# A change to a kernel

A Trainium2 kernel in raw Bass. Each change is traced through the code before it is run; then its result is given, and at the end why.

## The inputs

The reference program's inputs, by name, type and shape:

~~~text
x: float32 [4, 512, 512]
ctx_1024: float32 [4, 512, 256]
g_xattn: float32 [2]
g_ffn: float32 [2]
L0_xattn_in_proj_w: float32 [512, 256]
L0_xattn_conv_w: float32 [512, 4]
L0_xattn_conv_b: float32 [512]
L0_xattn_x_proj_w: float32 [48, 512]
L0_xattn_dt_proj_w: float32 [512, 16]
L0_xattn_dt_proj_b: float32 [512]
L0_xattn_A_log: float32 [512, 16]
L0_xattn_D: float32 [512]
L0_ffn_gate_weight: float32 [16, 512]
L0_ffn_expert_bias: float32 [16]
L0_ffn_gate_proj: float32 [16, 256, 512]
L0_ffn_up_proj: float32 [16, 256, 512]
L0_ffn_down_proj: float32 [16, 512, 256]
L0_ffn_shared_gate: float32 [256, 512]
L0_ffn_shared_up: float32 [256, 512]
L0_ffn_shared_down: float32 [512, 256]
L1_xattn_in_proj_w: float32 [512, 256]
L1_xattn_conv_w: float32 [512, 1, 4]
L1_xattn_conv_b: float32 [512]
L1_xattn_x_proj_w: float32 [48, 512]
L1_xattn_dt_proj_w: float32 [512, 16]
L1_xattn_dt_proj_b: float32 [512]
L1_xattn_A_log: float32 [512, 16]
L1_xattn_D: float32 [512]
L1_ffn_base_w: float32 [512, 512]
L1_ffn_base_b: float32 [512]
L1_ffn_router_w: float32 [8, 512]
L1_ffn_router_b: float32 [8]
L1_ffn_lora_A: float32 [8, 512, 16]
L1_ffn_lora_B: float32 [8, 16, 512]
~~~

## The kernel

This version passes the check below. Parts that the changes do not touch are left out, as marked.

~~~python
from contextlib import ExitStack
import concourse.bass as bass
from concourse import mybir
F32 = mybir.dt.float32
I32 = mybir.dt.int32
U32 = mybir.dt.uint32
ALU = mybir.AluOpType
ACT = mybir.ActivationFunctionType
AX = mybir.AxisListType
P = 128
NB, L, D = 4, 512, 512
DM, NS, DR, DC = 256, 16, 16, 4
ET, QT, KC = D // P, L // P, DM // P
NT = NB * QT
NE, TOPK, NGRP, GKEEP, SCALING = 16, 4, 4, 2, 2.5
GSZ = NE // NGRP
INNER = 256
IT = INNER // P
TILE = 256
RT = TILE // P
CHUNKS = (NB * L * TOPK + NE * (P - 1)) // P
FULL, HALF = 32, 15
NTILE = FULL + HALF
WGU = ET * INNER
WPK = 2 * WGU + IT * D
E1, RANK1, LSCALE = 8, 16, 2.0
MR = E1 * RANK1 + E1
EPS = 1e-5
# ... lines 29 to 39 left out
BLOCKS = [1 if k else RT for k in KINDS]
DONE = [sum(BLOCKS[:j]) for j in range(NTILE + 1)]
NCH = RT * FULL + HALF
PAIRS = TOPK * NT
PPR = 8
# ... lines 45 to 48 left out
def build(nc, t):
    with ExitStack() as ctx:
        def sb(name, shape, dt=F32):
            return ctx.enter_context(nc.sbuf_tensor(name, shape, dt))
        def sem(name):
            return ctx.enter_context(nc.semaphore(name))
        X = sb("x_res", [P, NT, D])
        Y = sb("y_scan", [P, NB, ET, L])
        DEL = sb("delta", [P, 2, ET, L])
        DU = sb("du", [P, 2, ET, L])
        DA = sb("decay", [P, 2, 2, L])
        W = sb("state", [P, 4, 2, L])
        BC = sb("bc_rows", [P, 4, 2, L])
        SW = sb("softplus_tmp", [P, ET, L])
        ZS = sb("z_gate", [P, QT, D])
        YSB = sb("expert_out", [P, RT, D])
        HB = sb("hidden", [P, 2, 2 * TILE])
        MW = sb("expert_w", [P, 2, WPK])
        CTX = sb("ctx_t", [P, KC, L])
        INW = sb("in_w", [P, KC, D])
        XPW = sb("xproj_w", [P, 2, ET, DR + 2 * NS])
        DTW = sb("dt_w", [DR + 2 * NS, D])
        CH = sb("chan", [P, 2, ET, CHC])
        AN = sb("neg_a", [P, 2, ET, NS])
        XDBL = sb("x_dbl", [DR + 2 * NS, L])
        ID = sb("ident", [P, P])
# ... lines 75 to 81 left out
        MV = sb("mean_var", [P, QT, 2])
        RS = sb("rstd", [P, QT])
        NBI = sb("neg_mean_rstd", [P, QT])
        RK = sb("rank", [P, NT, NE])
        CW = sb("route_w", [P, NT, NE])
        SEL = sb("selected", [P, NT, NE])
        SM = sb("small", [P, 8, QT * NE])
        SLU = sb("slots", [P, TOPK, NT], U32)
        CWK = sb("slot_w", [P, TOPK, NT])
        TE = sb("tile_expert", [P, NTILE], I32)
        def flat(ap):
            return ap.rearrange("p a b -> p (a b)")
        ST = SM[:, 7, 0:QT * 6].rearrange("p (q s) -> p q s", s=6)
        XN, XNT = Y[:, 2], Y[:, 3]
        T1, T2 = flat(ZS[:, 0:2]), flat(ZS[:, 2:4])
        IDX = SEL[:, :, :].rearrange("p t e -> p (t e)")[:, 0:NCH].bitcast(I32)
        FREE = MW[:, 1, 4 * L:]
        COUNT1 = FREE[:, 0:P]
        ROWID, NROWID, NROW1 = FREE[:, P:P + NT], FREE[:, P + NT:P + 2 * NT], FREE[:, P + 2 * NT:P + 2 * NT + PAIRS]
        CHUNK1 = SM[:, 5, 0:PAIRS]
        TAPS = [flat(YSB[:, :, :])[:, i * P:(i + 1) * P] for i in range(RT * D // P)]
        TAPS += [FREE[:, 2 * P + i * P:3 * P + i * P] for i in range(ET * (DC - 1) - len(TAPS))]
        ROWHOT = [v.rearrange("p (c r) -> p c r", r=P) for v in (flat(XN[:, 0:2]), flat(XN[:, 2:4]), T1)]
        CHUNKHOT = [v.rearrange("p (t k j) -> p t k j", k=TOPK, j=NCH) for v in (
# ... lines 106 to 114 stand in the diff
        BB = SW[:, 0, :]
        DAS = [DA[:, 0], DA[:, 1]] + [
            MW[:, 1, a * 2 * L:(a + 1) * 2 * L].rearrange("p (m n) -> p m n", m=2) for a in range(2)]
        XN1, XNT1 = [DEL[:, 0], DEL[:, 1]], [DU[:, 0], DU[:, 1]]
        MID, MIDT = BC[:, 0, 0:1].rearrange("p a (q n) -> p (a q) n", q=QT), BC[:, 1, 0]
# ... lines 120 to 123 left out
        MIDL = [bank[:, 0:2 * MR].rearrange("p (q m) -> p q m", m=MR) for bank in (PRE[0], AUX[0])]
        XT = PS[:, 0:2].rearrange("p a (k r) -> p a k r", k=ET // 2)
        bc_d = nc.dram_tensor("bc_d", (STAGES, 2 * NS, L), F32, kind="Internal").ap()
        xn_d = nc.dram_tensor("xn_d", (NB * L, D), F32, kind="Internal").ap()
        ys_d = nc.dram_tensor("ys_d", (NCH * P, D), F32, kind="Internal").ap()
        ys_c = ys_d.rearrange("(c p) n -> p c n", p=P)
# ... lines 130 to 132 left out
        ld_chan, ld_proj, ld_small, ld_shared = sem("ld_chan"), sem("ld_proj"), sem("ld_small"), sem("ld_shared")
        ld_x = [sem(f"ld_x{b}") for b in range(NB)]
        ld_inw, ld_dtw, ld_ffn1 = sem("ld_inw"), sem("ld_dtw"), sem("ld_ffn1")
        ctx_in, bc_stored = sem("ctx_in"), sem("bc_stored")
        bc_in = [sem(f"bc_in{u}") for u in range(BODY)]
        xn_stored = sem("xn_stored")
        xs_in = [sem(f"xs_in{i}") for i in range(2)]
        tw_in = [sem(f"tw_in{i}") for i in range(2)]
        ys_stored, out_stored = sem("ys_stored"), sem("out_stored")
        gathered = [sem(f"gathered{q}") for q in range(QT)]
        masks, zeroed, a_ready, tg_ready, counts = sem("masks"), sem("zeroed"), sem("a_ready"), sem("tg_ready"), sem("counts")
        inproj_done, tap_first, conv_step, u_ready = sem("inproj_done"), sem("tap_first"), sem("conv_step"), sem("u_ready")
        taps_ready, conv_done = sem("taps_ready"), sem("conv_done")
        xproj_done, xdbl_ready, dt_done, dt_read = sem("xproj_done"), sem("xdbl_ready"), sem("dt_done"), sem("dt_read")
        e_ready, w1_ready, corr_ready, ln_ready = sem("e_ready"), sem("w1_ready"), sem("corr_ready"), sem("ln_ready")
        relu_added, bias_ready, bias_added = sem("relu_added"), sem("bias_ready"), sem("bias_added")
        delta_ready, seed_ready, du_ready = sem("delta_ready"), sem("seed_ready"), sem("du_ready")
        da_ready, mulb_done, scan_done = sem("da_ready"), sem("mulb_done"), sem("scan_done")
        mulc_done, w_free, y_half, y4_ready = sem("mulc_done"), sem("w_free"), sem("y_half"), sem("y4_ready")
        var_ready, std_step, std_ready, zn_ready, zs_ready = sem("var_ready"), sem("std_step"), sem("std_ready"), sem("zn_ready"), sem("zs_ready")
        yg_done, yt_done, xacc = sem("yg_done"), sem("yt_done"), sem("xacc")
        xn_ready, xnt_done, xnt_ready = sem("xn_ready"), sem("xnt_done"), sem("xnt_ready")
        router_done, sc_ready, ranked = sem("router_done"), sem("sc_ready"), sem("ranked")
        counted, counts_read, slots_ready = sem("counted"), sem("counts_read"), sem("slots_ready")
        split_ready, placed, rowhot, chunkhot = sem("split_ready"), sem("placed"), sem("rowhot"), sem("chunkhot")
        indexed, index_ready = sem("indexed"), sem("index_ready")
        shgu_done, shsil_ready, shh_ready, shdown_done, shacc = (
            sem("shgu_done"), sem("shsil_ready"), sem("shh_ready"), sem("shdown_done"), sem("shacc"))
        xt_done, xst_ready, gu_done, sil_ready, h_ready = (
            sem("xt_done"), sem("xst_ready"), sem("gu_done"), sem("sil_ready"), sem("h_ready"))
        hg_ready, y_done, yev, dve_step = sem("hg_ready"), sem("y_done"), sem("yev"), sem("dve_step")
        combined, exp_ready, shift_ready = sem("combined"), sem("exp_ready"), sem("shift_ready")
        mid_done, midg_ready, midt_done, midt_ready, ffn_done, x_final = (
            sem("mid_done"), sem("midg_ready"), sem("midt_done"), sem("midt_ready"), sem("ffn_done"), sem("x_final"))
# ... lines 167 to 170 left out
        def rows_of(j):
            if j % 2 == 0:
                return ZS[:, 0:RT]
            return Y[:, 3, 0:RT] if j < SWAP else CTX[:, :, :]
# ... lines 175 to 181 left out
        def rows_in(j):
            return 16 * sum(BLOCKS[i] for i in range(j % 2, j + 1, 2))
        def convs(s):
            return 3 * ET * (s - FIRST_B) if s else 0
        def lay(s):
# ... lines 187 to 192 stand in the diff
            if s < FIRST_B:
                k = i * HPT + c
                return k % NS, k // NS, k % BODY
            return i * BODY + c // 2, c % 2, c // 2
        def row_loads(s, i, c):
# ... lines 198 to 206 left out
        def _(sp):
            def load_ctx(s):
# ... lines 209 to 211 left out
                sp.dma_start(CTX[:, :, :], t["ctxT"].rearrange("(k p) n -> p k n", p=P)[:, :, b * L:(b + 1) * L]
                             ).then_inc(ctx_in, 16)
            def load_layer_in(layer):
                if layer:
                    sp.wait_ge(inproj_done, ET * NB)
                sp.dma_start(INW[:, :, :], t[f"in_wT{layer}"].rearrange("(k p) n -> p k n", p=P)).then_inc(ld_inw, 16)
# ... lines 218 to 221 left out
            def load_rows(s, n, u):
                src = bc_d[s].rearrange("(c n) l -> n c l", c=2)[n:n + 1, :, :]
                sp.dma_start(BC[:, u, :, :], src.rearrange("a c l -> (a c) l").partition_broadcast(P)
# ... lines 225 to 234 left out
            def load_tile_w(j, slot):
                if j >= 2:
                    sp.wait_ge(y_done, DONE[j - 1])
                at = expert_at(j)
# ... lines 239 to 241 left out
            def store_tile(j):
                sp.wait_ge(yev, DONE[j + 1])
                at, n = chunk_of(j), BLOCKS[j]
                sp.dma_start(ys_c[:, at:at + n, :], YSB[:, 0:n, :]).then_inc(ys_stored, 16)
# ... lines 246 to 256 left out
            for b in range(NB):
                sp.dma_start(X[:, b * QT:(b + 1) * QT, :], x_t[b]).then_inc(ld_x[b], 16)
            sp.dma_start(MW[:, 0, :], t["moe_w"][NE]).then_inc(ld_shared, 16)
            load_ctx(1)
            for s in range(NB):
# ... lines 262 to 270 left out
                if s:
                    sp.wait_ge(xn_ready, QT * s)
                    sp.dma_start(xn_t[s - 1], XN).then_inc(xn_stored, 16)
            sp.wait_ge(bc_stored, 16 * FIRST_B)
            for k in range(HS):
# ... lines 276 to 278 left out
                if k == 2 * HPT - 1:
                    sp.wait_ge(xn_ready, QT * NB)
# ... lines 281 to 311 left out
            sp.wait_ge(y_done, DONE[NTILE])
            for i in range(2):
                sp.wait_ge(tw_in[i], 16 * ((NTILE - i) // 2))
# ... lines 315 to 319 left out
            for b in range(NB - 1):
                sp.wait_ge(x_final, QT * (b + 1))
                sp.dma_start(out_t[b], X[:, b * QT:(b + 1) * QT, :]).then_inc(out_stored, 16)
            for q in range(QT):
                sp.wait_ge(x_final, QT * (NB - 1) + q + 1)
                sp.dma_start(out_t[NB - 1][:, q, :], X[:, (NB - 1) * QT + q, :]).then_inc(out_stored, 16)
            sp.wait_ge(out_stored, 16 * (NB - 1 + QT))
        @block.gpsimd
        def _(pool):
# ... lines 329 to 337 left out
            nc.gpsimd.affine_select(out=TRI[:, :, :], in_=TRI[:, :, :], compare_op=ALU.is_gt, fill=0.0, base=0,
                                    pattern=[[1, NE], [-1, NE]], channel_multiplier=0).then_inc(masks, 1)
            def mul_c(s, i, c):
# ... lines 341 to 346 left out
                nc.gpsimd.tensor_tensor(W[:, c % 4], W[:, c % 4], bcast2(BC[:, u, 1, :]), ALU.mult).then_inc(mulc_done, 1)
# ... lines 348 to 351 left out
            def gather_rows(j):
# ... lines 353 to 356 left out
                for r in range(BLOCKS[j]):
                    at = chunk_of(j) + r
                    nc.gpsimd.indirect_dma_start(
                        out=rows_of(j)[:, r, :], out_offset=None, in_=xn_d,
                        in_offset=bass.IndirectOffsetOnAxis(ap=IDX[:, at:at + 1], axis=0)).then_inc(xs_in[j % 2], 16)
# ... lines 362 to 371 left out
            for s in range(FIRST_B, STAGES):
                for i in range(TURNS):
                    for c in range(HPT):
                        mul_c(s, i, c)
                        m = TPS * (s - FIRST_B) + i * BODY + c // 2
                        if c % 2 == 0 and m + 2 < NTILE:
                            gather_rows(m + 2)
# ... lines 379 to 398 stand in the diff
            def conv_tap(s, pair):
                for et in (2 * pair, 2 * pair + 1):
                    conv_tap_one(s, et)
            def conv_tap_one(s, et):
                if s >= 2:
                    act.wait_ge(scan_done, HS * (s - 1) + PRE_SCAN)
                act.wait_ge(inproj_done, ET * s + et + 1)
                tap = nc.scalar.activation(DU[:, s % 2, et, :], pre_bank(s, et), ACT.Identity, bias=CH[:, lay(s), et, C_CB:C_CB + 1],
                                           scale=CH[:, lay(s), et, DC - 1:DC])
                if 1 <= s <= FIRST_B:
                    tap = nc.scalar.activation(DEL[:, s % 2, et, :], pre_bank(s, et), ACT.Copy)
                tap.then_inc(tap_first, 1)
            def make_taps(layer):
                if layer:
                    act.wait_ge(conv_done, ET * (NB - 1))
                for et in range(ET):
                    for j in range(DC - 1):
                        ins = nc.scalar.activation(TAPS[et * (DC - 1) + j], ID[:, :], ACT.Copy, scale=CH[:, layer, et, j:j + 1])
                ins.then_inc(taps_ready, 1)
            def silu_pair(s, pair):
                for et in (2 * pair, 2 * pair + 1):
                    act.wait_ge(conv_done, ET * (s - 1) + et + 1)
                    nc.scalar.activation(DU[:, s % 2, et, :], pre_bank(s, et), ACT.Silu).then_inc(u_ready, 1)
            def conv_silu(s):
                act.wait_ge(conv_step, convs(s) + 3 * ET)
                nc.scalar.activation(flat(DU[:, s % 2]), flat(DU[:, s % 2]), ACT.Silu).then_inc(u_ready, ET)
            def silu_one(s, et):
                act.wait_ge(conv_step, convs(s) + 3 * (et + 1))
                nc.scalar.activation(DU[:, s % 2, et, :], DU[:, s % 2, et, :], ACT.Silu).then_inc(u_ready, 1)
# ... lines 428 to 438 left out
            def step_abs_one(s, et):
                if 2 <= s < NB + 2:
                    act.wait_ge(yt_done, QT * (s - 1))
# ... lines 442 to 448 left out
                nc.scalar.activation(Y[:, yslot(s), et, :], dt_bank(s, et), ACT.Relu, bias=bias).then_inc(dt_read, 1)
# ... lines 450 to 457 left out
            def step_log(s):
                act.wait_ge(corr_ready, 2 * (s + 1))
                nc.scalar.activation(flat(DEL[:, s % 2]), flat(DEL[:, s % 2]), ACT.Ln, bias=1.0).then_inc(ln_ready, 2)
            def two(t, h):
                return flat(t[:, 2 * h:2 * h + 2])
            def exp_half(s, h):
                act.wait_ge(dt_read, ET * s + 2 * (h + 1))
                nc.scalar.activation(two(DEL[:, s % 2], h), two(DEL[:, s % 2], h), ACT.Exp, scale=-1.0).then_inc(e_ready, 1)
            def plus_half(s, h):
                act.wait_ge(e_ready, 2 * s + h + 1)
                act.wait_ge(delta_ready, 2 * s)
                nc.scalar.activation(two(SW, h), two(DEL[:, s % 2], h), ACT.Identity, bias=1.0).then_inc(w1_ready, 1)
            def log_half(s, h):
                act.wait_ge(corr_ready, 2 * s + h + 1)
                nc.scalar.activation(two(DEL[:, s % 2], h), two(DEL[:, s % 2], h), ACT.Ln, bias=1.0).then_inc(ln_ready, 1)
# ... lines 473 to 475 left out
            def seed_half(s, h):
                act.wait_ge(relu_added, 2 * s + h + 1)
                act.wait_ge(u_ready, ET * (s + 1))
                for et in (2 * h, 2 * h + 1):
                    ins = nc.scalar.activation(Y[:, yslot(s), et, :], DU[:, s % 2, et, :], ACT.Identity,
                                               scale=CH[:, lay(s), et, C_D:C_D + 1])
                ins.then_inc(seed_ready, 1)
            def z_gate(f):
                act.wait_ge(zn_ready, 2 * f + 1)
                b = f % NB
                for q in range(QT):
                    ins = nc.scalar.activation(ZS[:, q, :], X[:, b * QT + q, :], ACT.Silu, bias=NBI[:, q:q + 1],
                                               scale=RS[:, q:q + 1])
                ins.then_inc(zs_ready, 1)
            def norm(f, xn):
                act.wait_ge(zn_ready, 2 * f + 2)
                if 0 < f < NB:
                    act.wait_ge(xn_stored, 16 * f)
                for q in range(QT):
                    nc.scalar.activation(xn[:, q, :], X[:, (f % NB) * QT + q, :], ACT.Identity, bias=NBI[:, q:q + 1],
                                         scale=RS[:, q:q + 1]).then_inc(xn_ready, 1)
# ... lines 497 to 502 stand in the diff
            def rstd_exp(v):
                act.wait_ge(std_step, v + 1)
                nc.scalar.activation(RS[:, :], RS[:, :], ACT.Exp, scale=-0.5).then_inc(std_ready, 1)
            def decay(s, i, c):
                n = da_slots(s, i)
                state, half, _ = place(s, i, c)
                act.wait_ge(scan_done, i * HPT + (HS * s + c + 1 + PRE_SCAN - n))
                for m in range(2):
                    et = 2 * half + m
                    ins = nc.scalar.activation(DAS[c % n][:, m, 1:], DEL[:, s % 2, et, 1:], ACT.Exp,
                                               scale=AN[:, lay(s), et, state:state + 1])
                ins.then_inc(da_ready, 1)
            def keep_half(s):
                act.wait_ge(w_free, HS * s + NS + PRE_W)
                nc.scalar.activation(flat(Y[:, yslot(s), 0:2]), flat(PS[:, 0:2]), ACT.Copy).then_inc(y_half, 1)
            def mark_rows(n):
# ... lines 519 to 523 left out
                for c in range(PPR):
                    at = c % TOPK * NT + PPR // TOPK * n + c // TOPK
                    ins = nc.scalar.activation(hot[:, c, :], COUNT1, ACT.Abs, bias=NROW1[:, at:at + 1])
                ins.then_inc(placed, 1)
                act.wait_ge(placed, n + 1)
                for a in range(PPR // TOPK):
                    g = PPR // TOPK * n + a
                    own = flat(hot[:, TOPK * a:TOPK * a + TOPK, :])
                    ins = nc.scalar.activation(own, own, ACT.Relu, bias=ROWID[:, g:g + 1], scale=NROWID[:, g:g + 1])
                ins.then_inc(rowhot, 1)
# ... lines 534 to 543 left out
            def shared_tanh(b, it):
# ... lines 545 to 547 left out
                nc.scalar.activation(HB[:, it, :], AUX[0], ACT.Tanh, scale=0.5).then_inc(shsil_ready, 1)
# ... lines 549 to 560 left out
            def tile_out(j):
                if j:
                    act.wait_ge(ys_stored, j * 16)
                for r in range(BLOCKS[j]):
                    act.wait_ge(y_done, DONE[j] + r + 1)
                    nc.scalar.activation(YSB[:, r, :], out_bank(j, r), ACT.Copy).then_inc(yev, 1)
# ... lines 567 to 679 left out
            def tile_turn(s, i, prep):
                p = s + 1
                for u in range(BODY):
# ... lines 683 to 695 left out
                    if s == FIRST_B and n == 0:
                        act.wait_ge(w_free, HS * FIRST_B + PRE_W)
                        nc.scalar.activation(flat(Y[:, 0, 2:4]), flat(PS[:, 0:2]), ACT.Copy).then_inc(y4_ready, 1)
# ... lines 699 to 709 left out
                    if j < NTILE - 1:
# ... lines 711 to 720 left out
                    if j < NTILE - 1:
# ... lines 722 to 728 left out
            for s in range(FIRST_B, STAGES):
                act.wait_ge(delta_ready, 2 * (s + 1))
                for i in range(TURNS):
                    tile_turn(s, i, s + 1 < STAGES)
            act.wait_ge(ld_ffn1, 16 * 4)
# ... lines 734 to 745 stand in the diff
                    if l:
# ... lines 747 to 753 stand in the diff
        def _(pe):
            def in_proj(s, pair):
                pe.wait_ge(ctx_in, 16 * (s + 1))
                pe.wait_ge(ld_inw, 16 * (lay(s) + 1))
                if s:
                    pe.wait_ge(dt_read, ET * s)
                for et in (2 * pair, 2 * pair + 1):
                    if pair and s:
                        pe.wait_ge(u_ready, ET * s + et - 1)
                    for k in range(KC):
                        mm = nc.tensor.matmul(pre_bank(s, et), INW[:, k, et * P:(et + 1) * P], CTX[:, k, :],
                                              start=(k == 0), stop=(k == KC - 1))
                    mm.then_inc(inproj_done, 1)
            def in_one(s, et):
# ... lines 768 to 771 left out
                for k in range(KC):
                    mm = nc.tensor.matmul(pre_bank(s, et), INW[:, k, et * P:(et + 1) * P], CTX[:, k, :],
                                          start=(k == 0), stop=(k == KC - 1))
                mm.then_inc(inproj_done, 1)
            def conv(s, et):
# ... lines 777 to 779 left out
                nc.tensor.matmul(bank, ID[:, :], DU[:, s % 2, et, :], start=True, stop=True)
                for j in range(DC - 1):
                    sh = DC - 1 - j
                    mm = nc.tensor.matmul(bank[:, sh:], TAPS[et * (DC - 1) + j], DEL[:, s % 2, et, 0:L - sh],
# ... lines 784 to 789 left out
            def x_some(s, ets):
                pe.wait_ge(ld_proj, 32)
                for et in ets:
                    pe.wait_ge(u_ready, ET * s + et + 1)
                    mm = nc.tensor.matmul(PRE[0][0:DR + 2 * NS, :], XPW[:, lay(s), et, :], DU[:, s % 2, et, :],
# ... lines 795 to 824 left out
            def y_transposes(f, y, lts):
                pe.wait_ge(yg_done, f + 1)
                for lt in lts:
                    if lt >= 2:
                        pe.wait_ge(xacc, QT * f + lt - 1)
                    for et in range(ET):
                        mm = nc.tensor.transpose(AUX[lt % 2][:, et * P:(et + 1) * P], y[:, et, lt * P:(lt + 1) * P], ID[:, :])
                    mm.then_inc(yt_done, 1)
            def norm_transposes(f, xn, ks):
                pe.wait_ge(xn_ready, QT * (f + 1))
# ... lines 835 to 847 left out
            def shared_in(b, it):
# ... lines 849 to 853 left out
                for g in range(2):
                    for k in range(ET):
                        at = g * WGU + k * INNER + it * P
                        mm = nc.tensor.matmul(AUX[g], MW[:, 0, at:at + P], XNT[:, k, :], start=(k == 0), stop=(k == ET - 1))
                mm.then_inc(shgu_done, 1)
            def shared_out(b, qs):
                pe.wait_ge(shh_ready, IT * (b + 1))
                for q in qs:
                    for it in range(IT):
                        at = 2 * WGU + it * D
# ... lines 864 to 866 left out
            def tile_transposes(j, h):
# ... lines 868 to 870 left out
                for k in range(2):
                    for r in range(BLOCKS[j]):
                        at = (2 * h + k) * P
# ... lines 874 to 882 left out
            def tile_in(j):
# ... lines 884 to 886 left out
                for it in range(IT):
                    pe.wait_ge(h_ready, j * 2 + (it - 1 + PRE_H))
                    for g in range(2):
                        for k in range(ET):
                            at = g * WGU + k * INNER + it * P
# ... lines 892 to 894 left out
            def tile_out(j, it):
                u = j
                pe.wait_ge(h_ready, j * 2 + (it + 1 + PRE_H))
                for r in range(BLOCKS[j]):
                    if it == 0 and DONE[j] + r >= 2:
                        pe.wait_ge(yev, DONE[j] + r - 1)
                    at = 2 * WGU + it * D
# ... lines 902 to 913 left out
            for s in range(FIRST_B):
# ... lines 915 to 924 left out
                for c in range(HPT):
# ... lines 926 to 938 left out
                    if c == 5 and g >= 0:
                        pe.wait_ge(xacc, QT * (f + 1))
# ... lines 941 to 979 left out
            nc.tensor.matmul(AUX[1][:, 0:NT * NE], ON[:, :], sel, start=True, stop=True).then_inc(counted, 1)
# ... lines 981 to 1001 left out
            def tile_turn(s, i, prep):
                p = s + 1
                for u in range(BODY):
# ... lines 1005 to 1009 left out
                    for it in range(IT):
                        if j < NTILE - 1:
# ... lines 1012 to 1027 left out
            pe.wait_ge(xst_ready, 2 * NTILE)
            pe.wait_ge(yev, DONE[NTILE])
            def base(b, q):
                xnt = XNT1[b % 2]
                for k in range(ET):
                    nc.tensor.matmul(PS[:, q], xnt[:, k, q * P:(q + 1) * P], BW[:, k, :], start=(k == 0),
                                     stop=(k == ET - 1))
            for b in range(NB + 1):
                f, l = NB + b, b - 1
                if l >= 0:
                    if l:
                        pe.wait_ge(x_final, QT * l)
# ... lines 1040 to 1045 stand in the diff
                    mm.then_inc(midt_done, 1)
                if b < NB:
# ... lines 1048 to 1054 stand in the diff
                                         skip_group_check=True).then_inc(ffn_done, 1)
                if b < NB:
                    xnt = XNT1[b % 2]
                    norm_transposes(f, XN1[b % 2], range(ET))
                    pe.wait_ge(xnt_ready, ET * (f + 1))
# ... lines 1060 to 1065 left out
        def _(dve):
            steps = [0]
            def link(ins):
                steps[0] += 1
                ins.then_inc(dve_step, 1)
                dve.wait_ge(dve_step, steps[0])
            def conv(s, pair, taps=range(DC - 1)):
                sl = s % 2
                for m in taps:
                    j = DC - 2 - m
                    for h in range(2):
# ... lines 1077 to 1081 left out
                        nc.vector.scalar_tensor_tensor(
                            out=DU[:, sl, et, sh:], in0=pre_bank(s, et)[:, 0:L - sh], scalar=CH[:, lay(s), et, j:j + 1],
                            in1=DU[:, sl, et, sh:], op0=ALU.mult, op1=ALU.add).then_inc(conv_step, 1)
            def conv_one(s, et):
                for m in range(DC - 1):
# ... lines 1087 to 1092 left out
                    nc.vector.scalar_tensor_tensor(
                        out=DU[:, s % 2, et, sh:], in0=pre_bank(s, et)[:, 0:L - sh], scalar=CH[:, lay(s), et, j:j + 1],
                        in1=DU[:, s % 2, et, sh:], op0=ALU.mult, op1=ALU.add).then_inc(conv_step, 1)
# ... lines 1096 to 1102 left out
            def first_relu(h):
                sw = two(SW, h)
                dve.wait_ge(corr_ready, h + 1)
                nc.vector.tensor_tensor(sw, sw, two(Y[:, 0], h), ALU.add).then_inc(relu_added, 1)
# ... lines 1107 to 1116 left out
            def step_relu(s, h):
                sw = two(SW, h)
                dve.wait_ge(corr_ready, 2 * s + h + 1)
                nc.vector.tensor_tensor(sw, two(Y[:, yslot(s)], h), sw, ALU.subtract).then_inc(relu_added, 1)
# ... lines 1121 to 1125 left out
            def delta_u(s, h):
# ... lines 1127 to 1130 left out
                nc.vector.tensor_tensor(du, du, flat(DEL[:, s % 2, 2 * h:2 * h + 2]), ALU.mult).then_inc(du_ready, 1)
            def stats(b):
                for q in range(QT):
                    ins = nc.vector.bn_stats(ST[:, q, :], X[:, b * QT + q, :])
                link(ins)
                for q in range(QT):
                    ins = nc.vector.bn_aggr(MV[:, q, :], ST[:, q, :])
                link(ins)
                nc.vector.tensor_scalar(RS[:, :], MV[:, :, 1], EPS, None, ALU.add).then_inc(var_ready, 1)
            def scan_gate(f, y, src):
                dve.wait_ge(zs_ready, f + 1)
                nc.vector.tensor_tensor(flat(y), src, flat(ZS[:, :, :]), ALU.mult).then_inc(yg_done, 1)
            def gate_halves(f):
# ... lines 1144 to 1147 left out
                nc.vector.tensor_tensor(flat(y[:, 0:2]), flat(y[:, 0:2]), flat(ZS[:, 0:2]), ALU.mult).then_inc(yg_done, 1)
            def scan_add(f, lts, gate):
                for lt in lts:
                    dve.wait_ge(yt_done, QT * f + lt + 1)
                    xr = X[:, (f % NB) * QT + lt, :]
                    nc.vector.scalar_tensor_tensor(out=xr, in0=AUX[lt % 2], scalar=TG[:, gate:gate + 1], in1=xr, op0=ALU.mult,
                                                   op1=ALU.add).then_inc(xacc, 1)
            def norm_bias(v):
                dve.wait_ge(std_ready, v + 1)
# ... lines 1157 to 1168 left out
            def route(b0, b1, work, rank1, rank2):
# ... lines 1170 to 1185 left out
                top, lo, hi2 = row(3, gn), row(3, gn, gn), row(3, gn, 2 * gn)
# ... lines 1187 to 1202 left out
                for q in range(nq):
                    ins = nc.vector.max(out=largest[:, q, :], in_=masked[:, q, :])
# ... lines 1205 to 1225 left out
            def slots():
# ... lines 1227 to 1283 left out
                def of_rank(out, v):
                    for k in range(TOPK):
                        ins = nc.vector.scalar_tensor_tensor(out=parts[k], in0=RK[:, :, :], scalar=float(k + 1), in1=v,
                                                             op0=ALU.is_equal, op1=ALU.mult)
                    link(ins)
                    for k in range(TOPK):
                        ins = nc.vector.reduce_sum(out[:, k, :], parts[k], AX.X)
                    link(ins)
                of_rank(slk, slot)
                nc.vector.tensor_copy(SLU[:, :, :], slk).then_inc(slots_ready, 1)
                at = lambda v: v.rearrange("p (k t) -> p k t", k=TOPK)
# ... lines 1295 to 1319 left out
            def mul_b(s, i, c):
                _, h, u = place(s, i, c)
# ... lines 1322 to 1336 left out
            def add_y(s, k):
# ... lines 1338 to 1340 left out
                nc.vector.tensor_tensor(y, y, W[:, k % 4], ALU.add).then_inc(w_free, 1)
# ... lines 1342 to 1355 left out
            def shared_add(b, qs):
                for q in qs:
                    dve.wait_ge(shdown_done, QT * b + q + 1)
                    xr = X[:, b * QT + q, :]
# ... lines 1360 to 1381 left out
            for s in range(FIRST_B):
# ... lines 1383 to 1385 left out
                for c in range(HPT):
# ... lines 1387 to 1401 left out
                    if c == 5 and f >= 0:
                        scan_add(f, (2, 3), 0)
                        dve.wait_ge(xacc, QT * (f + 1))
# ... lines 1405 to 1416 left out
                for c in range(HPT):
# ... lines 1418 to 1422 left out
                    if c == 3:
                        dve.wait_ge(ld_x[s], 16)
                        if s:
                            dve.wait_ge(xn_ready, QT * s)
# ... lines 1427 to 1492 left out
                        conv_one(s + 1, n - 2)
                    if prep and n == TPS - 1:
                        delta_u(s + 1, 0)
            for s in range(FIRST_B, STAGES):
                for i in range(TURNS):
# ... lines 1498 to 1515 stand in the diff
                dve.wait_ge(mid_done, b + 1)
                for h in range(2):
                    ins = nc.vector.tensor_tensor(v8(0)[:, 2 * h:2 * h + 2, :], MIDL[h][:, :, E1 * RANK1:],
                                                  RB[:, :].unsqueeze(1).to_broadcast([P, 2, E1]), ALU.add)
                link(ins)
# ... lines 1521 to 1532 stand in the diff
                link(nc.vector.reduce_sum(m, v8(3), AX.X))
                link(nc.vector.reciprocal(m, m))
                link(nc.vector.tensor_scalar(m, m, LSCALE, None, ALU.mult))
                link(nc.vector.tensor_tensor(v8(3), v8(3), over_e(m), ALU.mult))
                if b:
                    dve.wait_ge(midt_done, b)
                by_expert = lambda v: v.rearrange("p q (e r) -> p q e r", r=RANK1)
                for h in range(2):
                    gates = v8(3)[:, 2 * h:2 * h + 2, :].unsqueeze(3).to_broadcast([P, 2, E1, RANK1])
                    ins = nc.vector.tensor_tensor(by_expert(MID[:, 2 * h:2 * h + 2, :]),
                                                  by_expert(MIDL[h][:, :, 0:E1 * RANK1]), gates, ALU.mult)
                ins.then_inc(midg_ready, 1)
            def lora_add(b):
                dve.wait_ge(bias_added, b + 1)
                for q in range(QT):
                    dve.wait_ge(ffn_done, QT * b + q + 1)
# ... lines 1549 to 1571 stand in the diff
def _layouts(a):
    import numpy as np
    f = {k: np.asarray(v) for k, v in a.items()}
    c = np.ascontiguousarray
    out = {"x": c(f["x"]), "ctxT": c(f["ctx_1024"].reshape(NB * L, DM).T),
           "gates": c(np.concatenate([f["g_xattn"], f["g_ffn"]])[None, :])}
    order = list(range(DR, DR + 2 * NS)) + list(range(DR))
    for layer in range(2):
        g = lambda n: f[f"L{layer}_xattn_{n}"]
        out[f"in_wT{layer}"] = c(g("in_proj_w").T)
        out[f"chan{layer}"] = c(np.concatenate(
            [g("conv_w").reshape(D, DC), g("conv_b")[:, None], g("dt_proj_b")[:, None], g("D")[:, None], g("A_log")], axis=1))
        out[f"xprojT{layer}"] = c(g("x_proj_w")[order].T)
        out[f"dtT{layer}"] = c(g("dt_proj_w").T)
    def packed(gate, up, down):
        n = gate.shape[0]
        rows = [w.transpose(0, 2, 1).reshape(n, ET, P, INNER).transpose(0, 2, 1, 3).reshape(n, P, WGU) for w in (gate, up)]
        rows.append(down.transpose(0, 2, 1).reshape(n, IT, P, D).transpose(0, 2, 1, 3).reshape(n, P, IT * D))
        return np.concatenate(rows, axis=2)
# ... lines 1591 to 1598 left out
    out["loraA"] = c(np.concatenate(
        [f["L1_ffn_lora_A"].transpose(1, 0, 2).reshape(D, E1 * RANK1), f["L1_ffn_router_w"].T], axis=1))
    out["loraB"] = c(f["L1_ffn_lora_B"].reshape(E1 * RANK1, D))
# ... lines 1602 to 1614 left out
~~~

## The check

Each version is built for the chip and then run in the instruction-level simulator with its race detector on. The run must end, and the outputs must be finite and agree with the reference within bounds. A version can fail by a data race, a semaphore race, a deadlock, NaN or inf, wrong values, a read of memory that it has not written, or a refusal by the build. The simulator fills memory that was never written with NaN and refuses most reads of bytes that still belong to an earlier tile. The race detector takes semaphore waits and drains, with what follows from them, as order. Queue order serves between TensorE's matmuls and transposes, except in the row-tile case below; on another engine it does not order a compute instruction's write after an earlier compute instruction's read, whatever the distance. It also counts as data races, when nothing orders them, two engines on one PSUM bank and 32-partition quadrant, reads included; two matmuls from different row tiles of one tiling mode into one bank and quadrant; and two Pool instructions in which different Q7 cores both read or both write the same 16 partitions, the cores being counted from each operand's start partition. A wait on an engine's compute instruction covers its earlier compute instructions. Most reads of SBUF or PSUM bytes last written under another tensor's name are refused, padding included.

## Change 1, to the kernel above

~~~diff
--- before.py
+++ after.py
@@ -106,9 +106,6 @@
             flat(YSB[:, :, :])[:, 0:PPR * NCH], T2[:, 0:PPR * NCH], FREE[:, 2 * L - PPR * NCH:2 * L])]
         XST = flat(ZS[:, RT:QT]).rearrange("p (k r) -> p k r", k=ET)
         HT = HB[:, :, :].rearrange("p s (i r) -> p s i r", i=IT)
-        GK = [W[:, 0:2].rearrange("p a b n -> p (a b) n"), W[:, 2:4].rearrange("p a b n -> p (a b) n"),
-              DA[:, :, :, :].rearrange("p a b n -> p (a b) n"),
-              MW[:, 1, 0:QT * D].rearrange("p (q n) -> p q n", q=QT)]
         BW = MW[:, 0, 0:ET * D].rearrange("p (k n) -> p k n", k=ET)
         LA = MW[:, 0, ET * D:ET * D + ET * MR].rearrange("p (k n) -> p k n", k=ET)
         LB = MW[:, 1, QT * D:QT * D + D]
@@ -187,6 +184,15 @@
             return s // NB
         def yslot(s):
             return s % 2 if s < NB else s - NB
+        def gathered_row(b, q, k):
+            if b == 0:
+                return ((DEL[:, 0, 0:2], DEL[:, 0, 2:4]), (DU[:, 0, 0:2], DU[:, 0, 2:4]), (ZS[:, 0:2], ZS[:, 2:4]),
+                        (HB, YSB))[q][k // 2][:, k % 2, :]
+            if b == 2:
+                return ((HB, YSB), (CTX, INW), (BC[:, 2], BC[:, 3]), (Y[:, 0, 0:2], Y[:, 0, 2:4]))[q][k // 2][:, k % 2, :]
+            if q == QT - 1:
+                return MW[:, 1, k * D:(k + 1) * D]
+            return ((W[:, 0], W[:, 1]), (W[:, 2], W[:, 3]), (DA[:, 0], DA[:, 1]))[q][k // 2][:, k % 2, :]
         def da_slots(s, turn):
             return 4 if s < FIRST_B else 2
         def place(s, i, c):
@@ -379,20 +385,32 @@
             def add_bias(b):
                 pool.wait_ge(bias_ready, 1)
                 pool.wait_ge(xn_ready, QT * (NB + b + 1))
+                if b + 1 < NB:
+                    pool.wait_ge(xacc, QT * (NB + b + 1) + 1)
                 xr = X[:, b * QT:(b + 1) * QT, :]
                 nc.gpsimd.tensor_tensor(xr, xr, BB.unsqueeze(1).to_broadcast([P, QT, D]), ALU.add).then_inc(bias_added, 1)
+            def gather_slots(b):
+                for q in range(QT):
+                    if b == 2 and q == 0:
+                        pool.wait_ge(combined, TOPK * QT)
+                    if b == 2 and q == QT - 1:
+                        pool.wait_ge(yt_done, QT * (NB + 1))
+                    if b == 3 and q == 0:
+                        pool.wait_ge(combined, TOPK * QT * 2)
+                    for k in range(TOPK):
+                        at = b * QT + q
+                        nc.gpsimd.indirect_dma_start(
+                            out=gathered_row(b, q, k), out_offset=None, in_=ys_d,
+                            in_offset=bass.IndirectOffsetOnAxis(ap=SLU[:, k, at:at + 1], axis=0)).then_inc(gathered[q], 16)
+            pool.wait_ge(ys_stored, 16 * NTILE)
+            gather_slots(0)
             pool.wait_ge(w_free, HS * STAGES + PRE_W)
-            pool.wait_ge(ys_stored, 16 * NTILE)
-            for g in range(NT):
-                b, q = g // QT, g % QT
-                if b:
-                    pool.wait_ge(combined, TOPK * QT * (b - 1) + (TOPK - 1) * QT + q + 1)
-                for k in range(TOPK):
-                    nc.gpsimd.indirect_dma_start(
-                        out=GK[q][:, k, :], out_offset=None, in_=ys_d,
-                        in_offset=bass.IndirectOffsetOnAxis(ap=SLU[:, k, g:g + 1], axis=0)).then_inc(gathered[q], 16)
-                if q == QT - 1 and b:
-                    add_bias(b - 1)
+            gather_slots(1)
+            gather_slots(2)
+            add_bias(0)
+            gather_slots(3)
+            add_bias(1)
+            add_bias(2)
             add_bias(NB - 1)
         @block.scalar
         def _(act):
@@ -497,6 +515,9 @@
             def rstd(v):
                 rstd_log(v)
                 rstd_exp(v)
+            def rstd_root(v):
+                act.wait_ge(var_ready, v + 1)
+                nc.scalar.activation(RS[:, :], RS[:, :], ACT.Sqrt).then_inc(std_ready, 1)
             def rstd_log(v):
                 act.wait_ge(var_ready, v + 1)
                 nc.scalar.activation(RS[:, :], RS[:, :], ACT.Ln).then_inc(std_step, 1)
@@ -734,12 +755,11 @@
             nc.scalar.activation(BB, BB, ACT.Copy, scale=TG[:, 3:4]).then_inc(bias_ready, 1)
             for b in range(NB + 1):
                 f, l = NB + b, b - 1
-                if b < NB:
-                    rstd(2 * f)
                 if l >= 0:
                     act.wait_ge(shift_ready, l + 1)
                     nc.scalar.activation(SM[:, 1, 0:QT * E1], SM[:, 0, 0:QT * E1], ACT.Exp).then_inc(exp_ready, 1)
                 if b < NB:
+                    rstd_root(2 * f)
                     z_gate(f)
                 if l >= 0:
                     act.wait_ge(midt_done, l + 1)
@@ -747,7 +767,7 @@
                         act.wait_ge(ffn_done, QT * l)
                     nc.scalar.activation(MIDT, PRE[1], ACT.Copy).then_inc(midt_ready, 1)
                 if b < NB:
-                    rstd(2 * f + 1)
+                    rstd_root(2 * f + 1)
                     norm(f, XN1[b % 2])
                     norm_t(f, XNT1[b % 2], range(ET))
         @block.tensor
@@ -1040,6 +1060,7 @@
                     base(l, 0)
                     base(l, 1)
                     base(l, 2)
+                    base(l, 3)
                     pe.wait_ge(midg_ready, l + 1)
                     for q in range(QT):
                         mm = nc.tensor.transpose(PRE[1][:, q * P:(q + 1) * P], MID[:, q, :], ID[:, :])
@@ -1048,7 +1069,6 @@
                     y_transposes(f, Y[:, b], (0, 1))
                     y_transposes(f, Y[:, b], (2, 3))
                 if l >= 0:
-                    base(l, 3)
                     pe.wait_ge(midt_ready, l + 1)
                     for q in range(QT):
                         nc.tensor.matmul(PS[:, q], MIDT[:, q * P:(q + 1) * P], LB, start=False, stop=True,
@@ -1498,18 +1518,31 @@
                     tile_turn(s, i, s + 1 < STAGES)
             add_y(s, HS - 2)
             add_y(s, HS - 1)
-            def combine(b):
-                steps_kq = [(k, q) for q in range(QT) for k in range(TOPK)] if b == 0 else [
-                    (k, q) for k in range(TOPK) for q in range(QT)]
-                for n, (k, q) in enumerate(steps_kq):
-                    if k:
-                        dve.wait_ge(combined, TOPK * QT * b + n - (QT if b else 1) + 1)
-                    else:
-                        dve.wait_ge(gathered[q], 16 * TOPK * (b + 1))
-                    xr, g = X[:, b * QT + q, :], b * QT + q
-                    nc.vector.scalar_tensor_tensor(out=xr, in0=GK[q][:, k, :], scalar=CWK[:, k, g:g + 1], in1=xr,
-                                                   op0=ALU.mult, op1=ALU.add).then_inc(combined, 1)
-                dve.wait_ge(combined, TOPK * QT * (b + 1))
+            def combine_one(b, n, q, k, last):
+                if k:
+                    dve.wait_ge(combined, TOPK * QT * b + n - last + 1)
+                else:
+                    dve.wait_ge(gathered[q], 16 * TOPK * (b + 1))
+                xr, g = X[:, b * QT + q, :], b * QT + q
+                nc.vector.scalar_tensor_tensor(out=xr, in0=gathered_row(b, q, k), scalar=CWK[:, k, g:g + 1], in1=xr,
+                                               op0=ALU.mult, op1=ALU.add).then_inc(combined, 1)
+            def combine(b, lo, hi):
+                for n in range(lo, hi):
+                    combine_one(b, n, n % QT, n // QT, QT)
+            def row_stats(b, q):
+                dve.wait_ge(combined, TOPK * QT * b + TOPK * (q + 1))
+                return nc.vector.bn_stats(ST[:, q, :], X[:, b * QT + q, :])
+            def variances():
+                for q in range(QT):
+                    ins = nc.vector.bn_aggr(MV[:, q, :], ST[:, q, :])
+                link(ins)
+                link(nc.vector.tensor_scalar(RS[:, :], MV[:, :, 1], EPS, None, ALU.add))
+                nc.vector.reciprocal(RS[:, :], RS[:, :]).then_inc(var_ready, 1)
+            def tail_stats(b):
+                for q in range(QT):
+                    ins = nc.vector.bn_stats(ST[:, q, :], X[:, b * QT + q, :])
+                link(ins)
+                variances()
             v8 = lambda i: SM[:, i, 0:QT * E1].rearrange("p (q e) -> p q e", e=E1)
             over_e = lambda v: v.unsqueeze(2).to_broadcast([P, QT, E1])
             def lora_logits(b):
@@ -1521,12 +1554,14 @@
                 m = SM[:, 2, 0:QT]
                 link(nc.vector.reduce_max(m, v8(0), AX.X))
                 nc.vector.tensor_tensor(v8(0), v8(0), over_e(m), ALU.subtract).then_inc(shift_ready, 1)
-            def lora_gates(b):
+            def lora_shares(b):
                 m = SM[:, 2, 0:QT]
                 dve.wait_ge(exp_ready, b + 1)
                 link(nc.vector.reduce_sum(m, v8(1), AX.X))
                 link(nc.vector.reciprocal(m, m))
                 link(nc.vector.tensor_tensor(v8(1), v8(1), over_e(m), ALU.mult))
+            def lora_gates(b):
+                m = SM[:, 2, 0:QT]
                 rank_of(v8(3), v8(1), E1, TRI[:, 0:E1, 0:E1], flat(SW[:, 1:2]), flat(SW[:, 2:3]))
                 link(nc.vector.tensor_scalar(v8(3), v8(3), 2.0, None, ALU.is_lt))
                 link(nc.vector.tensor_tensor(v8(3), v8(3), v8(1), ALU.mult))
@@ -1549,23 +1584,38 @@
                     xr = X[:, b * QT + q, :]
                     nc.vector.scalar_tensor_tensor(out=xr, in0=PS[:, q], scalar=TG[:, 3:4], in1=xr, op0=ALU.mult,
                                                    op1=ALU.add).then_inc(x_final, 1)
+            for q in range(QT):
+                for k in range(TOPK):
+                    combine_one(0, TOPK * q + k, q, k, 1)
+                if q < QT - 1:
+                    row_stats(0, q)
+            link(row_stats(0, QT - 1))
+            variances()
             for b in range(NB + 1):
                 f, l = NB + b, b - 1
-                if b < NB:
-                    combine(b)
-                    dve.wait_ge(xn_ready, QT * f)
-                    stats(b)
+                if 0 < b < NB:
+                    combine(b, QT, TOPK * QT)
                 if l >= 0:
                     lora_logits(l)
+                if 0 < b < NB:
+                    dve.wait_ge(combined, TOPK * QT * (b + 1))
+                    dve.wait_ge(xn_ready, QT * f)
+                    tail_stats(b)
+                if l >= 0:
+                    lora_shares(l)
                 if b < NB:
                     norm_bias(2 * f)
                 if l >= 0:
                     lora_gates(l)
                 if b < NB:
                     scan_gate(f, Y[:, b], flat(Y[:, b]))
+                    if b + 1 < NB:
+                        combine(b + 1, 0, 2)
                     scan_add(f, range(QT), 1)
                     dve.wait_ge(xacc, QT * (f + 1))
-                    stats(b)
+                    tail_stats(b)
+                    if b + 1 < NB:
+                        combine(b + 1, 2, QT)
                     norm_bias(2 * f + 1)
                 if l >= 0:
                     lora_add(l)
~~~

### Trace

1. Hunks in diff order:
 - `GK` is removed.
 - `gathered_row(b, q, k)` spreads rows over DEL, DU, ZS, HB, YSB (b=0), W, DA, MW (b=1,3), and HB, YSB, CTX, INW, BC, Y[:,0] (b=2).
 - `add_bias` gains an `xacc` wait.
 - The Pool gather loop becomes `gather_slots(0..3)`, with fewer `combined` waits. It still increments `gathered[q]`.
 - ACT gets `rstd_root` (Sqrt), and the Exp moves ahead of it.
 - PE issues `base(l,3)` earlier.
 - DVE splits combine, stats and lora_gates, adds a reciprocal on RS, and interleaves combine(b+1).

2. Shapes of the new destinations. `W[:,0]` is [P,2,L], `HB` is [P,2,512], `YSB` is [P,2,512], `CTX` and `INW` are [P,2,512], and `BC[:,2]` is [P,2,L]. `[:, k % 2, :]` gives [P,512] in each. The slices `DEL[:,0,0:2]` and `Y[:,0,2:4]` do too. All are SBUF, legal for an indirect DMA issued from Pool. Shapes close.

3. Is batch 0's destination free before `w_free`? `pool.wait_ge(ys_stored, 16 * NTILE)` implies every `yev`, so the last tile's PE reads of HB and ZS are over and the YSB stores have landed. DEL[:,0] and DU[:,0] belong to even stages. Pool has already passed its mul_c loop through the last, odd stage, which depends on that stage's scans, so the even stage's readers are behind it. Closed on the printed lines.

4. Batches 1 to 3. W, DA and MW[:,1] come after `pool.wait_ge(w_free, HS * STAGES + PRE_W)`, as before. For b=2, q=0, `combined >= 16` covers the batch 0 reads of HB and YSB. BC[:,2:4] avoids MID (BC[:,0]) and MIDT (BC[:,1]). Y[:,0] waits for `yt_done >= 4*5 = 20`, when the f=4 transposes have finished reading it. Batch 3 waits for `combined >= 32`, which ends batch 1's reads of W, DA and MW. The buffers themselves are protected against overwriting.

5. Can Pool and DVE block each other? Batch 2 needs yt_done 20, reached in DVE iteration 0, whose early combine(1,0,4) needs only batch 1 gathers. add_bias(0) needs xn_ready 20 and xacc 21; the first scan_add of f=5 gives 21 in iteration 1, before lora_add(0) waits for bias_added 1. combine(2,0,4) in iteration 1 needs batch 2, issued ahead of add_bias(0). Batch 3 needs combined 32, reached in iteration 1. add_bias(1) needs xacc 25, and add_bias(2) needs 29, each met before its lora_add. No cycle.

6. DVE combine counts. Batch 0: n=4q+k, last=1, so k>0 waits for `combined >= n`, the preceding link. Batch 1: q-major inside k, last=4, so n=4 waits for 16+4-4+1=17, i.e. item (k=0,q=0). Last n=15 waits for 28, item 11. row_stats(0,q) waits for 4(q+1). These agree.

7. RS. The old path was Ln, then Exp with scale -0.5. The new path is linked add, reciprocal, then Sqrt: 1/sqrt(var+eps) in both. `var_ready` still counts one per v and `std_ready` one per v. RS rewriting after z_gate follows `zs_ready`; after norm it follows `xn_ready`. The bn_aggr link precedes the next bn_stats into ST. Closed.

8. ACT order in a middle trip: Exp waits for `shift_ready` from lora_logits, which DVE issues before tail_stats, and `lora_shares` waits for exp_ready after tail_stats. The orders match. PE's base(l,3) writes PS bank 3 after `x_final >= QT*l`, covering all four earlier bank reads; for l=0 `pe.wait_ge(yev, DONE[NTILE])` before the loop covers the tile work's reads of it. Closed.

9. Removed with the old Pool loop: `pool.wait_ge(combined, TOPK*QT*(b-1) + (TOPK-1)*QT + q + 1)` before each group of four gathers. It guarded GK and also ensured DVE had passed its wait on `gathered[q]` for batch b-1 before batch b could increment that semaphore. Does anything replace the second role?
 - Pool now issues batch 0: four DMAs on gathered[0], total 64. It then waits only for w_free and issues batch 1: four more on gathered[0], total 128.
 - The last w_free increment comes from `add_y(s, HS - 1)`, which DVE issues before `combine_one(0, 0, 0, 0, 1)` with its `dve.wait_ge(gathered[q], 64)`.
 - So w_free orders nothing after that wait, and Pool never waits on `gathered` itself.

10. Numbers for q=0. DVE waits for 64. Batch 0's k=0,1,2 may have given 48 and its k=3 gather 10 of 16, while batch 1's k=0 gather has given 6: the sum is 64 with six engines' shares of batch 0's k=3 row missing. The Trainium skill's DMA page (Why a DMA increments its semaphore by 16) describes this: two in-flight DMAs sharing a semaphore can fill each other's count, so each in-flight slot needs its own. It also says that DMAs through one queue are not ordered in completion. One Pool queue therefore closes nothing. The wait can be met by different increments.

11. The pattern repeats. Batch 2, q=0 waits for combined 16, which shows only that batch 0 was consumed; DVE's wait for gathered[0] >= 128 is later, so batch 2's increments can meet it. For q=3, yt_done 20 is also reached before `combine(1, 2, QT)`. Batch 3 after combined 32 leaves batch 2's wait for 192 open for q=2 and q=3 likewise. By contrast, loads issued back to back with separate waits, such as `ld_x[b]`, have one semaphore each.

12. Weighing. Buffer reuse, counts, deadlock order, RS arithmetic and PSUM banks close. The fault is the threshold 64 on `gathered[q]`, with batch 1's increments not ordered after it. It exists structurally, whatever the timing. A data race on the fetched row would be its consequence, but the semaphore ambiguity is met at the wait itself. The forecast is a semaphore race. The remaining doubt is whether the checker treats gathers on one Pool queue as completing in order.

Verdict before the run: it fails with a semaphore race (chance of passing: 17 in 100).

### Result

The version failed with a semaphore race.

~~~text
SemaphoreRace: DVE (I-12027) waits for semaphore $124 gathered0 >= 64, which can be met by Pool (I-2401) (incremented it to 16), Pool (I-2404) (incremented it to 32), Pool (I-2407) (incremented it to 48), Pool (I-2410) (incremented it to 64) and also by Pool (I-2410) (incremented it to 64), Pool (I-2450) (incremented it to 80), Pool (I-2453) (incremented it to 96), Pool (I-2456) (incremented it to 112): on hardware the wait may pass after either.
~~~

## Trying a fix

Steps 9 and 10 found it, and step 11 its repeats: `gathered0 >= 64` counts batch 0's gathers (I-2401 to I-2410), while I-2450 to I-2456 are batch 1's. Two sets of `gathered`, alternating by batch, part the batches; `combined` already orders reuse of each set.

~~~diff
--- before.py
+++ after.py
@@ -137,5 +137,5 @@
         tw_in = [sem(f"tw_in{i}") for i in range(2)]
         ys_stored, out_stored = sem("ys_stored"), sem("out_stored")
-        gathered = [sem(f"gathered{q}") for q in range(QT)]
+        gathered = [sem(f"gathered{q}") for q in range(2 * QT)]
         masks, zeroed, a_ready, tg_ready, counts = sem("masks"), sem("zeroed"), sem("a_ready"), sem("tg_ready"), sem("counts")
         inproj_done, tap_first, conv_step, u_ready = sem("inproj_done"), sem("tap_first"), sem("conv_step"), sem("u_ready")
@@ -402,5 +402,5 @@
                         nc.gpsimd.indirect_dma_start(
                             out=gathered_row(b, q, k), out_offset=None, in_=ys_d,
-                            in_offset=bass.IndirectOffsetOnAxis(ap=SLU[:, k, at:at + 1], axis=0)).then_inc(gathered[q], 16)
+                            in_offset=bass.IndirectOffsetOnAxis(ap=SLU[:, k, at:at + 1], axis=0)).then_inc(gathered[b % 2 * QT + q], 16)
             pool.wait_ge(ys_stored, 16 * NTILE)
             gather_slots(0)
@@ -1523,5 +1523,5 @@
                     dve.wait_ge(combined, TOPK * QT * b + n - last + 1)
                 else:
-                    dve.wait_ge(gathered[q], 16 * TOPK * (b + 1))
+                    dve.wait_ge(gathered[b % 2 * QT + q], 16 * TOPK * (b // 2 + 1))
                 xr, g = X[:, b * QT + q, :], b * QT + q
                 nc.vector.scalar_tensor_tensor(out=xr, in0=gathered_row(b, q, k), scalar=CWK[:, k, g:g + 1], in1=xr,
~~~

Batches 0 and 2 share one set, 1 and 3 the other, with thresholds 64 and 128. Batch 2 is issued after `combined` 16 and batch 3 after 32, so their increments follow the earlier waits on the same semaphores. Four more semaphores are needed, which should fit. The remaining risk is a data race that the first fault hid, perhaps on a buffer whose other users are left out; the printed readers of the new destinations are covered. Chance of passing: 82 in 100.

The patched version passed the check.

The pass confirms that two sets of `gathered`, with thresholds 64 and 128, close the race for all four batches, and that no second fault was hidden behind it in the check; the patched version was not run on a chip. It cures the fault. Batch 1's gathers are still issued without waiting for DVE to consume batch 0, so no overlap is given up; the price is four more semaphores.

## Why change 1 failed

The deciding rule: for a wait for at least a count, an increment that the wait does not count, but that could meet it in place of one that it counts, must be ordered after the wait, or after the increments that it counts. Batch 1's increments were ordered after neither.

The earlier kernel used the same semaphore and threshold. Pool's removed wait on `combined` protected it: for b=1, q=0 it is 0 + 12 + 0 + 1 = 13, which DVE reaches only after its wait on `gathered[0]`.

A chip could be harmed, because DVE could read rows that have not landed (not run).

The trace in hindsight. The forecast was right, by the right cause; steps 9 and 10 decided it. The result settles step 12's doubt whether gathers on one Pool queue count as ordered for this wait: their increments of one semaphore do not.

Step 11's further overlaps recount correctly (128 for batch 1, 192 for batch 2's q=2 and q=3). The message names only the first, and the patched version removes them all.

Step 5 is false in "whose early combine(1,0,4)": only `combine(b + 1, 0, 2)` precedes `scan_add`, and `combine(b + 1, 2, QT)` follows it. The finding of no cycle stands.

Step 7's "after norm it follows `xn_ready`" holds by a direct wait only for b > 0: the first `variances()` in the tail no longer has `dve.wait_ge(xn_ready, QT * f)` before it.

Step 3's "Closed on the printed lines" overstates: it calls the last stage odd and rests on what `mul_c` waits for, but the value of `STAGES` and part of `mul_c` are left out. Step 8's l=0 remark partly rests on left-out lines.

To carry over. When a producer's wait on its consumer is dropped, check that wait's second role: it may be what orders the next batch's increments after the consumer's earlier wait on the same semaphore, which is needed where they could meet that wait in place of the increments that it counts, unless they are ordered after those.
